# A change to a kernel

A Trainium2 kernel in raw Bass for eight cores. Each change is traced through the code before it is run; then its result is given, and at the end why.

## The inputs

The reference program's inputs, by name, type and shape, before any split over the cores:

~~~text
L0_attn_x: float32 [16, 2048, 1024]
L0_attn_past_kv: float32 [16, 64, 64]
L0_attn_W_qkv: float32 [1024, 3072]
L0_attn_gn_weight: float32 [16]
L0_attn_gn_bias: float32 [16]
L0_ffn_Wq: float32 [1024, 2560]
L0_ffn_Wkv: float32 [1024, 5120]
L0_ffn_Ws: float32 [1024, 40]
L0_ffn_Wd: float32 [1024, 40]
L0_ffn_Wo: float32 [64, 5120]
~~~

## The kernel

This version passes the check below. Parts that the changes do not touch are left out, as marked.

~~~python
import numpy as np
import ml_dtypes
import concourse.bass as bass
import concourse.mybir as mybir
from concourse.alu_op_type import AluOpType as OP
from concourse.bass_utils import run_bass_kernel_spmd
from contextlib import ExitStack
F32 = mybir.dt.float32
BF16 = mybir.dt.bfloat16
AF = mybir.ActivationFunctionType
AX = mybir.AxisListType
NB = 2
T = 2048
C = 1024
NT = 16
NCT = 8
NH = 16
NP = 8
EF = 5
NPF = 4
NPAIR = 8
EPS = 1e-5
MARGIN = 1.01
CHUNKS = (
    ((0, 0, 512),),
    ((0, 512, 640), (1, 0, 384)),
    ((1, 384, 640), (2, 0, 256)),
    ((2, 256, 640), (3, 0, 128)),
    ((3, 128, 640),),
)
SEMS = (
    "c0", "const", "pkvz", "pkvd", "pkv", "mbz", "wsd", "whl", "wlow", "dg0", "dg1",
    "xl0", "xl1", "xl2", "bs", "lst", "lnl", "rstd", "nrm", "th0", "th1", "tl0", "tl1",
    "wB0", "wB1", "pj", "qk", "vv", "qg", "kt", "kd", "st", "sm", "um", "rec", "mb", "ro", "re", "rs", "rst0", "rst1",
    "gnv", "gnr", "gna", "gnw", "rrl", "tm", "xb", "x1", "xst0", "xst1", "xst2", "hic", "lo", "lge", "gc", "gat",
    "wF0", "wF1", "wF2", "gt", "ac", "su", "qt0", "qt1", "sq", "mx", "gm", "ga", "gd", "bc", "vo",
    "sg", "ex", "pv", "rl", "oe", "wo", "woz", "zp", "ze", "xr0", "xr1", "yv", "yo0", "yo1",
)
def make_consts():
    c = {}
    c["c_identb"] = np.eye(128, dtype=np.float32).astype(ml_dtypes.bfloat16)
    gamma = 1.0 - 2.0 ** (-5.0 - np.arange(NH, dtype=np.float64))
# ... lines 43 to 75 left out
    def step(name, i):
        next(S[name][i], None)
    def rest(name, i):
        for _ in S[name][i]:
            pass
    for t in range(NT):
        for _ in range(3):
# ... lines 83 to 118 left out
    for A in range(NPAIR):
# ... lines 120 to 141 left out
def build():
    nc = bass.Bass("TRN2", target_bir_lowering=False)
    d = {}
    d["x"] = nc.dram_tensor("x", [NB, T, C], F32, kind="ExternalInput").ap()
    d["Wqkv"] = nc.dram_tensor("Wqkv", [C, 3 * C], F32, kind="ExternalInput").ap()
    d["pkv"] = nc.dram_tensor("pkv", [NP, 128, 64], F32, kind="ExternalInput").ap()
    d["gnw"] = nc.dram_tensor("gnw", [NH], F32, kind="ExternalInput").ap()
    d["gnb"] = nc.dram_tensor("gnb", [NH], F32, kind="ExternalInput").ap()
    d["Wq"] = nc.dram_tensor("Wq", [C, 2560], F32, kind="ExternalInput").ap()
    d["Wkv"] = nc.dram_tensor("Wkv", [C, 5120], F32, kind="ExternalInput").ap()
    d["Wswd"] = nc.dram_tensor("Wswd", [C, 80], F32, kind="ExternalInput").ap()
    d["Wo"] = nc.dram_tensor("Wo", [320, 1024], F32, kind="ExternalInput").ap()
    for k, v in make_consts().items():
        dt = BF16 if v.dtype == ml_dtypes.bfloat16 else F32
        d[k] = nc.dram_tensor(k, list(v.shape), dt, kind="ExternalInput").ap()
    d["y"] = nc.dram_tensor("y", [NB, T, C], F32, kind="ExternalOutput").ap()
    x1d = nc.dram_tensor("x1d", [NB, T, C], F32).ap()
    rd = nc.dram_tensor("rd", [NB, T, C], BF16).ap()
    with ExitStack() as top:
        def sb(st, name, shape, dt):
            return st.enter_context(nc.sbuf_tensor(name, shape, dt))
# ... lines 163 to 166 left out
        e2 = sb(top, "e2", [128, 128], BF16)
        two = sb(top, "two", [2, 130], F32)
        cols = sb(top, "cols", [128, 8], F32)
        gnwB = sb(top, "gnwB", [128, NH], F32)
        gnbB = sb(top, "gnbB", [128, NH], F32)
        whi = sb(top, "whi", [128, 8 * 80], BF16)
        wlo = sb(top, "wlo", [128, 8 * 80], BF16)
        gates_f = [sb(top, f"gatesf{i}", [128, NT * 80], F32) for i in range(2)]
        wsdf = gates_f[1]
        mask_b = [sb(top, f"maskb{i}", [128, NT * 80], BF16) for i in range(2)]
        mv = sb(top, "mv", [128, 2 * NT], F32)
        lnv = sb(top, "lnv", [128, NT], F32)
        rstd = sb(top, "rstd", [128, NT], F32)
        st12 = sb(top, "st12", [128, 12], F32)
        gnst = sb(top, "gnst", [128, 32 * 6], F32)
        gnc = sb(top, "gnc", [128, 48], F32)
        nm = sb(top, "nm", [2, 16], F32)
        bias = sb(top, "bias", [128, 4], F32)
        rl = sb(top, "rl", [128, 8], F32)
        sq = sb(top, "sq", [128, 512], BF16)
        acc = [sb(top, f"acc{i}", [128, 256], F32) for i in range(2)]
        qs = [sb(top, f"qs{i}", [128, 512], BF16) for i in range(2)]
        xn = [sb(top, f"xn{i}", [128, NCT * T], BF16) for i in range(2)]
        wF = [sb(top, f"wF{i}", [128, 8 * 640], BF16) for i in range(2)]
        with ExitStack() as p4:
            qT = [sb(p4, "qT0", [128, T], BF16)]
            kT = [sb(p4, "kT0", [128, T], BF16)]
            va = [sb(p4, "va0", [128, 32 * 65], BF16)]
            prod = [sb(p4, f"prod{i}", [128, 1280], BF16) for i in range(3)]
            wF.append(sb(p4, "wF2", [128, 8 * 640], BF16))
            qT.append(sb(p4, "qT1", [128, T], BF16))
            kT.append(sb(p4, "kT1", [128, T], BF16))
            va.append(sb(p4, "va1", [128, 32 * 65], BF16))
            P = [[sb(p4, f"P{i}{j}", [128, 512], BF16) for j in range(2)] for i in range(4)]
            o_all = sb(p4, "oall", [128, NT * 512], BF16)
            with ExitStack() as p3:
                xs = [sb(p3, f"xs{i}", [128, C], F32) for i in range(3)]
                tmp = sb(p3, "tmp", [128, C], F32)
                hi = [sb(p3, f"hi{i}", [128, C], BF16) for i in range(2)]
                lo = sb(p3, "lo", [128, C], BF16)
                xlT = [sb(p3, f"xlT{i}", [128, C], BF16) for i in range(2)]
                rr = sb(p3, "rr", [128, C], BF16)
                ge = sb(p3, "ge", [128, 320], F32)
                gs = sb(p3, "gs", [128, 320], F32)
                gcnt = sb(p3, "gcnt", [128, 320], F32)
                gcmp = ge
            with ExitStack() as p5:
                wo = sb(p5, "wo", [128, 3 * 1024], BF16)
                x1s = [sb(p5, f"x1s{i}", [128, C], F32) for i in range(2)]
                zprod = [sb(p5, f"zp{i}", [128, 8 * 320 + 64], BF16) for i in range(2)]
                zT = [sb(p5, f"zT{i}", [128, 384], BF16) for i in range(2)]
        with ExitStack() as p2:
            qB = [sb(p2, "qB0", [128, T], BF16)]
            kB = [sb(p2, "kB0", [128, T], BF16)]
            vB = [sb(p2, "vB0", [128, T], BF16)]
# ... lines 222 to 237 left out
            pkvb = sb(p2, "pkvb", [128, NP * 128], BF16)
        PJ = [top.enter_context(nc.psum_tensor(f"PJ{i}", [128, 512], F32)) for i in range(3)]
        RB = top.enter_context(nc.psum_tensor("RB", [128, 512], F32))
        SP_ = [top.enter_context(nc.psum_tensor(f"S{i}", [128, 512], F32)) for i in range(2)]
        SR = [SP_[0], SP_[1], RB, PJ[2]]
        with ExitStack() as ps1:
            TPB = ps1.enter_context(nc.psum_tensor("TPB", [128, 2048], BF16))
        with ExitStack() as ps2:
            UP = [ps2.enter_context(nc.psum_tensor(f"U{i}", [128, 512], F32)) for i in range(2)]
        s = {n: top.enter_context(nc.semaphore("s_" + n)) for n in SEMS}
        NCONST = 8
        def hi_landed(eng, n):
            eng.wait_ge(s[f"th{n % 2}"], 16 * (n // 2 + 1))
        def lo_landed(eng, m):
            eng.wait_ge(s[f"tl{m % 2}"], 16 * (m // 2 + 1))
        def x_landed(eng, n):
            eng.wait_ge(s[f"xl{n % 3}"], 16 * (n // 3 + 1))
        def x1_stored(eng, last):
            for k in range(3):
                count = sum(1 for n in range(32, last + 1) if n % 3 == k)
                if count:
                    eng.wait_ge(s[f"xst{k}"], 16 * count)
        def retention_over(eng):
            eng.wait_ge(s["re"], 64)
            eng.wait_ge(s["rs"], 64)
            eng.wait_ge(s["rst0"], 16 * 32)
            eng.wait_ge(s["rst1"], 16 * 32)
        def pair_free(eng, A):
            if A == 1:
                retention_over(eng)
            elif A >= 2:
                eng.wait_ge(s["pv"], (A - 1) * 64)
        def row_tile(n):
            return d["x"][n // 16 % 2, n % 16 * 128:(n % 16 + 1) * 128, :]
        def blocks(q):
            if q == 0:
                return [(kind, blk) for blk in range(4) for kind in range(3)]
            return [(kind, blk) for kind in range(3) for blk in range(4)]
        def pj_ring(width):
            n = 0
            while True:
                yield n + 1, PJ[n % width[0]]
                n += 1
        def sync_program(sy):
            def load_x(n):
                sy.dma_start(out=xs[n % 3][:, :], in_=row_tile(n)).then_inc(s[f"xl{n % 3}"], 16)
            def decay(q):
                p = q % NP
                sy.dma_start(out=dm[q % 2][:, :], in_=d["c_dmask"][:, p * 256:(p + 1) * 256]).then_inc(s[f"dg{q % 2}"], 16)
                sy.dma_start(out=gq[q % 2][:, :], in_=d["c_gq"][:, p * 128:(p + 1) * 128]).then_inc(s[f"dg{q % 2}"], 16)
            def transpose_hi(n):
                b, t = n // 16 % 2, n % 16
                sy.dma_start_transpose(out=xn[b].ap().rearrange("p (a t) -> p a t", a=NCT)[:, :, t * 128:(t + 1) * 128],
                                       in_=hi[n % 2][:, :]).then_inc(s[f"th{n % 2}"], 16)
            def ln1(b):
                for t in range(NT):
                    n = b * 16 + t
                    yield
                    yield
                    sy.wait_ge(s["nrm"], n + 1)
                    if n + 3 < 34:
                        load_x(n + 3)
                    transpose_hi(n)
                    yield
            def qkv(q):
                yield
            def ret(q):
                def store(g):
                    k = q * 4 + g
                    sy.wait_ge(s["re"], k + 1)
                    sy.dma_start(out=rd[q // NP, g * 512:(g + 1) * 512, q % NP * 128:(q % NP + 1) * 128].rearrange(
                        "(c t) j -> t c j", c=4), in_=rst[k % 2].ap().rearrange("p (c j) -> p c j", c=4)).then_inc(
                            s[f"rst{k % 2}"], 16)
# ... lines 311 to 330 left out
            def load_r(m):
                sy.dma_start(out=rr[:, :], in_=rd[m // 16, m % 16 * 128:(m % 16 + 1) * 128, :]).then_inc(s["rrl"], 16)
            def gn(b):
                if b:
                    sy.wait_ge(s["tm"], 16 * b)
                sy.wait_ge(s["rst0"], 16 * 16 * (b + 1))
                sy.wait_ge(s["rst1"], 16 * 16 * (b + 1))
                load_r(b * 16)
                yield
# ... lines 340 to 365 left out
            def proj(A):
                p = A % NPF
                for g in range(12):
                    for c in range(5):
                        if c == 1 and 1 <= g <= 8:
                            u = g - 1
                            v = A * 8 + u
                            kind, w = u // 4, u % 4
                            sy.wait_ge(s["su"], A * 24 + 2 * u + 2)
                            if w == 0:
                                pair_free(sy, A)
                            sy.dma_start_transpose(
                                out=(kT if kind else qT)[p % 2][:, w * 512:(w + 1) * 512].rearrange("p (a t) -> p a t", a=4),
                                in_=qs[v % 2][:, :]).then_inc(s[f"qt{v % 2}"], 16)
                        yield
            def att(A):
                yield
            def out(b):
                def store_y(t):
                    sy.wait_ge(s["yv"], (b * 16 + t + 1) * 2)
                    sy.dma_start(out=d["y"][b, t * 128:(t + 1) * 128, :], in_=x1s[t % 2][:, :]).then_inc(
                        s[f"yo{t % 2}"], 16)
                x1_stored(sy, 63)
                sy.wait_ge(s["lo"], 32)
                for i in range(NT + 2):
# ... lines 391 to 399 left out
                    yield
            sy.dma_start(out=cols[:, :], in_=d["c_cols"]).then_inc(s["c0"], 16)
            for n in range(3):
                load_x(n)
# ... lines 404 to 415 left out
        def gpsimd_program(g):
            def weights_b(q):
                p = q % NP
                for kind in range(3):
                    g.dma_start(out=wB[q % 2][:, kind * 1024:(kind + 1) * 1024].rearrange("p (a j) -> p a j", a=8),
                                in_=d["Wqkv"].rearrange("(a p) j -> p a j", p=128)[
                                    :, :, kind * C + p * 128:kind * C + (p + 1) * 128]).then_inc(s[f"wB{q % 2}"], 16)
            def weights_f(i):
                p, kind = i // 3 % NPF, i % 3
                w = d["Wq"] if kind == 0 else d["Wkv"]
                c0 = p * 640 + (2560 if kind == 2 else 0)
                g.dma_start(out=wF[kind].ap().rearrange("p (a j) -> p a j", a=8),
                            in_=w.rearrange("(a p) j -> p a j", p=128)[:, :, c0:c0 + 640]).then_inc(s[f"wF{kind}"], 16)
            def ln1(b):
                yield
            def qkv(q):
                if q + 1 < 2 * NP:
                    if q:
                        g.wait_ge(s["vv"], q * 4)
                    weights_b(q + 1)
                yield
            def ret(q):
# ... lines 438 to 440 left out
                for blk in range(4):
# ... lines 442 to 447 left out
                    g.tensor_tensor(out=qg[:, c0:c0 + 512].rearrange("p (c t) -> p c t", c=4),
                                    in0=qB[q % 2][:, c0:c0 + 512].rearrange("p (c t) -> p c t", c=4),
                                    in1=gq[q % 2].ap().unsqueeze(1).to_broadcast([128, 4, 128]),
                                    op=OP.mult).then_inc(s["qg"], 1)
                    yield
            def gn(b):
                yield
            def prep(b):
                def x_plus_bias(m):
                    n = 32 + m
                    x_landed(g, n)
                    x3 = xs[n % 3].ap().rearrange("p (h j) -> p h j", h=NH)
                    g.tensor_tensor(out=x3, in0=x3, in1=gnc[:, 32:48].unsqueeze(2).to_broadcast([128, NH, 64]),
                                    op=OP.add).then_inc(s["xb"], 1)
                g.wait_ge(s["gnw"], b + 1)
                x_plus_bias(b * 16)
                for t in range(NT):
                    m = b * 16 + t
                    g.wait_ge(s["rrl"], 16 * (m + 1))
                    if m:
                        g.wait_ge(s["lo"], m)
                    g.tensor_tensor(out=tmp.ap().rearrange("p (h j) -> p h j", h=NH),
                                    in0=rr.ap().rearrange("p (h j) -> p h j", h=NH),
                                    in1=gnc[:, 16:32].unsqueeze(2).to_broadcast([128, NH, 64]),
                                    op=OP.mult).then_inc(s["tm"], 1)
                    for _ in range(4):
                        yield
                    if t + 1 < NT:
                        x_plus_bias(m + 1)
                    yield
                    g.wait_ge(s["hic"], m + 1)
                    if m:
                        lo_landed(g, m - 1)
                    g.tensor_tensor(out=lo[:, :], in0=tmp[:, :], in1=hi[m % 2][:, :], op=OP.subtract).then_inc(s["lo"], 1)
                    yield
            def proj(A):
                p = A % NPF
                def expert_sum(c):
                    gc = A * 24 + c
                    u, half = c // 2, c % 2
                    kind, w = u // 4, u % 4
                    v = A * 8 + u
                    pr = prod[gc % 3].ap().rearrange("p (k h e j) -> p k h e j", k=2, e=EF, h=2)
                    a4, b4 = (z.ap().rearrange("p (k h j) -> p k h j", k=2, h=2) for z in acc)
                    g.wait_ge(s["gt"], A * 96 + 4 * c + 4)
                    if gc:
                        g.wait_ge(s["su"], gc)
                    g.tensor_tensor(out=a4, in0=pr[:, :, :, 0], in1=pr[:, :, :, 1], op=OP.add).then_inc(s["ac"], 1)
                    g.tensor_tensor(out=b4, in0=pr[:, :, :, 2], in1=pr[:, :, :, 3], op=OP.add).then_inc(s["ac"], 1)
                    g.wait_ge(s["ac"], 3 * gc + 2)
                    g.tensor_tensor(out=a4, in0=a4, in1=b4, op=OP.add).then_inc(s["ac"], 1)
                    g.wait_ge(s["ac"], 3 * gc + 3)
                    if kind < 2:
                        if half == 0 and v >= 2:
                            g.wait_ge(s[f"qt{v % 2}"], 16 * (v // 2))
                        dst = qs[v % 2][:, half * 256:(half + 1) * 256].rearrange("p (k h j) -> p k h j", k=2, h=2)
                    else:
                        if w == 0 and half == 0:
                            pair_free(g, A)
                        k0 = w * 4 + half * 2
                        dst = va[p % 2].ap().rearrange("p (k h j) -> p k h j", h=2, j=65)[:, k0:k0 + 2, :, 0:64]
                    g.tensor_tensor(out=dst, in0=a4, in1=pr[:, :, :, 4], op=OP.add).then_inc(s["su"], 1)
                if A == NPF:
                    x1_stored(g, 63)
                    g.wait_ge(s["lo"], 32)
                    for c in range(3):
                        n = 128 if c < 2 else 64
                        g.dma_start(out=wo[0:n, c * 1024:(c + 1) * 1024],
                                    in_=d["Wo"][c * 128:c * 128 + n, :]).then_inc(s["wo"], 16)
                for r in range(12):
                    i = A * 3 + r // 4
                    for c in range(5):
                        if r % 4 == 0 and c == 0 and i + 2 < 3 * NPAIR:
                            if i:
                                g.wait_ge(s["gt"], 32 * i)
                            else:
                                g.wait_ge(s["um"], 32)
                                g.wait_ge(s["vv"], 64)
                            weights_f(i + 2)
                        if c == 0 and r:
                            expert_sum(2 * r - 1)
                        if c == 3:
                            expert_sum(2 * r)
                        yield
                expert_sum(23)
            def att(A):
                yield
            def out(b):
                yield
# ... lines 537 to 552 left out
            def bank(signal, reads=1):
                k = n_pj[0] % width[0]
                if holder[k] is not None:
                    te.wait_ge(s[holder[k][0]], holder[k][1])
                n_pj[0] += 1
                filled[signal] = filled.get(signal, 0) + reads
                holder[k] = (signal, filled[signal])
                return PJ[k]
            def ln1(b):
                yield
# ... lines 563 to 592 left out
                def scores(g):
                    if q * 4 + g:
                        te.wait_ge(s["sm"], (q * 4 + g) * 2)
                    for c in range(4):
                        t0 = (g * 4 + c) * 128
                        for hh in range(2):
                            mm = te.matmul(SP_[hh][:, c * 128:(c + 1) * 128], kb[hh * 64:hh * 64 + 64, t0:t0 + 128],
                                           qb[hh * 64:hh * 64 + 64, t0:t0 + 128], start=True, stop=True)
                    mm.then_inc(s["st"], 1)
# ... lines 602 to 653 left out
            def gn(b):
                yield
                te.wait_ge(s["gnv"], b * 5 + 3)
                te.matmul(bank("gnr")[:, 0:2], meanm[:, :], gnc[:, 0:2], start=True, stop=True).then_inc(s["pj"], 1)
                yield
# ... lines 659 to 680 left out
            def proj(A):
                b = A // NPF
                def chunk(r, c):
                    kind, w = r // 4, r % 4
                    if w == 0 and c == 0:
                        te.wait_ge(s[f"wF{kind}"], 16 * (A + 1))
                    ps = bank("gt", len(CHUNKS[c]))
                    o = 0
                    for i, c0, c1 in CHUNKS[c]:
                        t = w * 4 + i
                        for a in range(NCT):
                            mm = te.matmul(ps[:, o:o + c1 - c0], xn[b][:, a * T + t * 128:a * T + (t + 1) * 128],
                                           wF[kind][:, a * 640 + c0:a * 640 + c1], start=(a == 0), stop=(a == NCT - 1))
                        o += c1 - c0
                    mm.then_inc(s["pj"], 1)
                for r in range(12):
                    for c in range(5):
                        chunk(r, c)
                        if c == 1 and 2 <= r <= 9:
                            te.wait_ge(s["sq"], A * 8 + r - 1)
                            te.matmul(bank("mx")[:, :], e2[:, :], sq[:, :], start=True, stop=True).then_inc(s["pj"], 1)
                        if r == 10 and c == 2:
                            te.wait_ge(s["gd"], A + 1)
                            te.matmul(bank("bc")[:, 0:2], two[:, 0:128], nm[:, 14:16], start=True,
                                      stop=True).then_inc(s["pj"], 1)
                        yield
            def att(A):
                p = A % NPF
                qt, kt_, v_ = qT[p % 2], kT[p % 2], va[p % 2]
                te.wait_ge(s["qt0"], 64 * (A + 1))
                te.wait_ge(s["qt1"], 64 * (A + 1))
                te.wait_ge(s["su"], (A + 1) * 24)
                te.wait_ge(s["vo"], A + 1)
                if A == 0:
                    te.wait_ge(s["rec"], 240)
                    te.wait_ge(s["sm"], 128)
                    te.wait_ge(s["re"], 64)
                    te.wait_ge(s[holder[2][0]], holder[2][1])
                    width[0] = 2
                for e in range(66):
                    for f in ((e, e + 1) if e % 2 == 0 and e < 64 else ()):
                        ib, j = f // 16, f % 16
                        for hh in range(2):
                            si = (A * 64 + f) * 2 + hh
                            if si >= 4:
                                te.wait_ge(s["ex"], si - 3)
                            te.matmul(SR[si % 4][:, :], kt_[hh * 64:hh * 64 + 64, j * 128:(j + 1) * 128],
                                      qt[hh * 64:hh * 64 + 64, ib * 512:(ib + 1) * 512], start=True,
                                      stop=True).then_inc(s["sg"], 1)
                    for f in ((e - 3, e - 2) if e % 2 == 1 and e >= 3 else ()):
                        ib, j = f // 16, f % 16
                        te.wait_ge(s["ex"], (A * 64 + f) * 2 + 2)
                        if j == 0 and A * 4 + ib:
                            te.wait_ge(s["oe"], (A * 4 + ib) * 2)
                        for hh in range(2):
                            for i4 in range(4):
                                mm = te.matmul(UP[hh][:, i4 * 65:(i4 + 1) * 65],
                                               P[f % 4][hh][:, i4 * 128:(i4 + 1) * 128],
                                               v_[:, (j * 2 + hh) * 65:(j * 2 + hh + 1) * 65],
                                               start=(j == 0 and i4 == 0), stop=(j == 15 and i4 == 3))
                        mm.then_inc(s["pv"], 1)
                    yield
# ... lines 743 to 771 left out
        def vector_program(v):
# ... lines 773 to 775 left out
            def own():
                n_gc[0] += 1
                v.wait_ge(s["gc"], n_gc[0])
            def stats(n, t):
                x_ = xs[n % 3]
                if n:
                    v.wait_ge(s["lst"], n)
                for half in range(2):
                    ins = v.bn_stats(out=st12[:, half * 6:(half + 1) * 6], in_=x_[:, half * 512:(half + 1) * 512])
                ins.then_inc(s["bs"], 1)
                v.wait_ge(s["bs"], n + 1)
                v.bn_aggr(out=mv[:, 2 * t:2 * t + 2], in_=st12[:, :]).then_inc(s["lst"], 1)
# ... lines 788 to 803 left out
            def qkv(q):
                for kind, blk in blocks(q):
                    next(ring)
                    yield
            def ret(q):
                p = q % NP
                def scores(g):
                    v.wait_ge(s["st"], q * 4 + g + 1)
                    if q * 4 + g >= 2:
                        v.wait_ge(s["ro"], q * 4 + g - 1)
                    for hh in range(2):
                        v.tensor_tensor(out=sd[g % 2][:, hh * 512:(hh + 1) * 512].rearrange("p (c t) -> p c t", c=4),
                                        in0=SP_[hh].ap().rearrange("p (c t) -> p c t", c=4),
                                        in1=dm[q % 2][:, hh * 128:(hh + 1) * 128].unsqueeze(1).to_broadcast([128, 4, 128]),
                                        op=OP.mult).then_inc(s["sm"], 1)
                def out_stats(g):
                    v.wait_ge(s["re"], q * 4 + g + 1)
                    v.bn_stats(out=gnst[:, (p * 4 + g) * 6:(p * 4 + g + 1) * 6], in_=rst[g % 2][:, :]).then_inc(s["rs"], 1)
# ... lines 822 to 826 left out
                if q == 1:
# ... lines 828 to 830 left out
                    v.scalar_tensor_tensor(out=wlo[:, :], in0=whi[:, :], scalar=-1.0, in1=wsdf[:, 0:640], op0=OP.mult,
                                           op1=OP.add).then_inc(s["wlow"], 1)
                yield
                v.wait_ge(s[f"dg{q % 2}"], 32 * (q // 2 + 1))
# ... lines 835 to 838 left out
                for c in range(15):
# ... lines 840 to 844 left out
                    else:
                        v.wait_ge(s["rec"], q * 15 + c)
                        v.scalar_tensor_tensor(out=Mf[:, c * 64:(c + 1) * 64], in0=Mf[:, (c - 1) * 64:c * 64],
                                               scalar=g128[:, p:p + 1], in1=u_, op0=OP.mult,
                                               op1=OP.add).then_inc(s["rec"], 1)
                yield
                scores(1)
# ... lines 852 to 865 left out
            def gn(b):
# ... lines 867 to 874 left out
                v.scalar_tensor_tensor(out=gnc[:, 1:2], in0=gnc[:, 2:3], scalar=gnc[:, 2:3], in1=gnc[:, 3:4],
                                       op0=OP.mult, op1=OP.add).then_inc(s["gnv"], 1)
                yield
                n, ps = next(ring)
# ... lines 879 to 881 left out
                v.scalar_tensor_tensor(out=gnc[:, 6:7], in0=gnc[:, 4:5], scalar=gnc[:, 4:5], in1=gnc[:, 5:6],
                                       op0=OP.mult, op1=OP.subtract).then_inc(s["gnv"], 1)
                yield
                yield
                v.wait_ge(s["gna"], b * 2 + 2)
                v.tensor_scalar(out=gnc[:, 16:32], in0=gnwB[:, :], scalar1=gnc[:, 8:9], scalar2=None,
                                op0=OP.mult).then_inc(s["gnv"], 1)
                v.wait_ge(s["gnv"], g0 + 5)
                v.tensor_scalar(out=gnc[:, 32:48], in0=gnc[:, 16:32], scalar1=gnc[:, 4:5], scalar2=-1.0,
                                op0=OP.mult, op1=OP.mult).then_inc(s["gc"], 1)
                own()
                v.tensor_tensor(out=gnc[:, 32:48], in0=gnc[:, 32:48], in1=gnbB[:, :], op=OP.add).then_inc(s["gnw"], 1)
                yield
            def gates(b, w):
                def part(buf, lo_, dl):
                    return buf.ap().rearrange("p (g e) -> p g e", e=EF)[:, :, lo_:lo_ + EF - dl]
                v.wait_ge(s["lge"], (b * 4 + w + 1) * 4)
                v.tensor_scalar(out=ge[:, :], in0=ge[:, :], scalar1=1.0, scalar2=None, op0=OP.add).then_inc(s["gc"], 1)
                own()
                v.reciprocal(out=gs[:, :], in_=ge[:, :])
                v.tensor_copy(out=gcnt.ap().rearrange("p (g e) -> p g e", e=EF),
                              in_=cols[:, 3:8].unsqueeze(1).to_broadcast([128, 64, EF])).then_inc(s["gc"], 1)
                own()
                yield
                for dl in range(1, EF):
                    v.tensor_tensor(out=part(gcmp, 0, dl), in0=part(gs, dl, dl), in1=part(gs, 0, dl),
                                    op=OP.is_gt).then_inc(s["gc"], 1)
                    own()
                    v.tensor_tensor(out=part(gcnt, 0, dl), in0=part(gcnt, 0, dl), in1=part(gcmp, 0, dl),
                                    op=OP.add).then_inc(s["gc"], 1)
                    own()
                    v.tensor_tensor(out=part(gcnt, dl, dl), in0=part(gcnt, dl, dl), in1=part(gcmp, 0, dl),
                                    op=OP.subtract).then_inc(s["gc"], 1)
                    own()
                    if dl < EF - 1:
                        yield
                v.tensor_scalar(out=mask_b[b][:, w * 320:(w + 1) * 320], in0=gcnt[:, :], scalar1=3.0, scalar2=None,
                                op0=OP.is_lt).then_inc(s["gc"], 1)
                own()
                v.tensor_tensor(out=gates_f[b][:, w * 320:(w + 1) * 320], in0=gs[:, :],
                                in1=mask_b[b][:, w * 320:(w + 1) * 320], op=OP.mult).then_inc(s["gat"], 1)
                yield
            def prep(b):
                gate = iter(())
                for t in range(NT + 2):
                    m = b * 16 + t
                    n = 32 + m
                    next(gate, None)
                    yield
                    next(gate, None)
                    if t < NT:
                        v.wait_ge(s["tm"], m + 1)
                        v.wait_ge(s["xb"], m + 1)
                        v.tensor_tensor(out=xs[n % 3][:, :], in0=xs[n % 3][:, :], in1=tmp[:, :],
                                        op=OP.add).then_inc(s["x1"], 1)
                    yield
                    next(gate, None)
                    if t < NT:
                        v.wait_ge(s["x1"], m + 1)
                        stats(n, t)
                    yield
                    next(gate, None)
                    if t < NT:
                        v.wait_ge(s["rstd"], n + 1)
                        v.tensor_scalar(out=tmp[:, :], in0=xs[n % 3][:, :], scalar1=mv[:, 2 * t:2 * t + 1],
                                        scalar2=rstd[:, t:t + 1], op0=OP.subtract, op1=OP.mult).then_inc(s["nrm"], 1)
                    yield
                    if t > NT:
                        return
                    if t:
                        next(ring)
                    yield
                    if t and t % 4 == 0:
                        gate = gates(b, t // 4 - 1)
                        next(gate)
                    yield
            def proj(A):
                b, p = A // NPF, A % NPF
                pair_free(v, A)
                if A == 0:
                    v.wait_ge(s["ro"], 60)
                    v.wait_ge(s["gat"], 4)
                v.memset(va[p % 2].ap().rearrange("p (g j) -> p g j", j=65)[:, :, 64:65], 1.0).then_inc(s["vo"], 1)
                if A == NPF:
                    v.wait_ge(s["gat"], 8)
                for r in range(12):
                    kind, w = r // 4, r % 4
                    for c in range(5):
                        n, ps = next(ring)
                        v.wait_ge(s["pj"], n)
                        o = 0
                        for i, c0, c1 in CHUNKS[c]:
                            gc = A * 24 + 2 * r + i // 2
                            if c0 == 0 and i % 2 == 0 and gc >= 3:
                                v.wait_ge(s["su"], gc - 2)
                            k0 = (w * 4 + i) * 80 + (40 if kind == 0 else 0) + 2 * p * EF + c0 // 64
                            gate = gates_f[b][:, k0:k0 + (c1 - c0) // 64].unsqueeze(2).to_broadcast([128, (c1 - c0) // 64, 64])
                            v.tensor_tensor(
                                out=prod[gc % 3][:, i % 2 * 640 + c0:i % 2 * 640 + c1].rearrange("p (e j) -> p e j", j=64),
                                in0=ps[:, o:o + c1 - c0].rearrange("p (e j) -> p e j", j=64), in1=gate,
                                op=OP.mult).then_inc(s["gt"], 1)
                            o += c1 - c0
                        if c == 1 and 2 <= r <= 9:
                            u = r - 2
                            n, ps = next(ring)
                            v.wait_ge(s["pj"], n)
                            v.tensor_reduce(out=nm[:, u:u + 1], in_=ps[0:2, :], axis=AX.X, op=OP.max).then_inc(s["mx"], 1)
                            if u == 7:
                                v.wait_ge(s["mx"], A * 8 + 8)
                                v.tensor_reduce(out=nm[:, 8:10], in_=nm[:, 0:8].rearrange("p (q w) -> p q w", q=2),
                                                axis=AX.X, op=OP.max).then_inc(s["gm"], 1)
                                v.wait_ge(s["gm"], 2 * A + 1)
                                v.tensor_tensor(out=nm[:, 10:11], in0=nm[:, 8:9], in1=nm[:, 9:10],
                                                op=OP.mult).then_inc(s["gm"], 1)
                        if r == 10 and c == 0:
                            v.wait_ge(s["ga"], 2 * A + 2)
                            v.tensor_scalar(out=nm[:, 14:16], in0=two[:, 128:130], scalar1=nm[:, 12:13], scalar2=None,
                                            op0=OP.mult).then_inc(s["gd"], 1)
                        if r == 10 and c == 2:
                            next(ring)
                        yield
            def att(A):
                p = A % NPF
                width[0] = 2
                for e in range(66):
                    if e % 16 == 1 and e > 1:
                        ib = e // 16 - 1
                        v.wait_ge(s["pv"], A * 64 + e - 1)
                        for hh in range(2):
                            v.reciprocal(out=rl[:, hh * 4:hh * 4 + 4],
                                         in_=UP[hh][:, 0:260].rearrange("p (i j) -> p i j", j=65)[:, :, 64]).then_inc(
                                             s["rl"], 1)
                        v.wait_ge(s["rl"], 2 * (A * 4 + ib + 1))
                        o4 = o_all.ap().rearrange("p (t h j) -> p t h j", t=NT, h=8)
                        for hh in range(2):
                            v.tensor_tensor(out=o4[:, ib * 4:ib * 4 + 4, 2 * p + hh, :],
                                            in0=UP[hh][:, 0:260].rearrange("p (i j) -> p i j", j=65)[:, :, 0:64],
                                            in1=rl[:, hh * 4:hh * 4 + 4].unsqueeze(2).to_broadcast([128, 4, 64]),
                                            op=OP.mult).then_inc(s["oe"], 1)
                    yield
            def out(b):
                if b == 0:
# ... lines 1024 to 1027 left out
                    v.wait_ge(s["lge"], 32)
                    v.wait_ge(s["lo"], 32)
                    x1_stored(v, 63)
                    v.memset(wo[64:128, 2 * 1024:3 * 1024], 0.0).then_inc(s["woz"], 1)
# ... lines 1032 to 1034 left out
                for i in range(NT + 2):
                    for half in range(2):
                        if i < NT:
# ... lines 1038 to 1043 left out
                            v.tensor_tensor(out=z4, in0=o3.unsqueeze(2).to_broadcast([128, 4, EF, 64]),
                                            in1=m3.unsqueeze(3).to_broadcast([128, 4, EF, 64]),
                                            op=OP.mult).then_inc(s["zp"], 1)
                        if i >= 2:
                            t = i - 2
# ... lines 1049 to 1052 left out
                            v.tensor_tensor(out=x1s[t % 2][:, half * 512:(half + 1) * 512],
                                            in0=x1s[t % 2][:, half * 512:(half + 1) * 512],
                                            in1=ps[:, :], op=OP.add).then_inc(s["yv"], 1)
                        yield
                    if 1 <= i <= NT:
# ... lines 1058 to 1067 left out
        def scalar_program(sc):
            width = [3]
            ring = pj_ring(width)
            def inverse_std(n, t):
                sc.wait_ge(s["lst"], n + 1)
                sc.activation(out=lnv[:, t:t + 1], in_=mv[:, 2 * t + 1:2 * t + 2], func=AF.Ln, bias=cols[:, 0:1],
                              scale=1.0).then_inc(s["lnl"], 1)
                sc.wait_ge(s["lnl"], n + 1)
                sc.activation(out=rstd[:, t:t + 1], in_=lnv[:, t:t + 1], func=AF.Exp, scale=-0.5).then_inc(s["rstd"], 1)
            def ln1(b):
                inverse_std(b * 16, 0)
                for t in range(NT):
                    if t + 1 < NT:
                        inverse_std(b * 16 + t + 1, t + 1)
                    yield
                    yield
                    yield
            def qkv(q):
                for kind, blk in blocks(q):
                    n, ps = next(ring)
                    sc.wait_ge(s["pj"], n)
                    sc.copy(out=(qB, kB, vB)[kind][q % 2][:, blk * 512:(blk + 1) * 512],
                            in_=ps[:, :]).then_inc(s["vv" if kind == 2 else "qk"], 1)
                    yield
            def ret(q):
                def evict(g):
                    k = q * 4 + g
                    sc.wait_ge(s["ro"], k + 1)
                    if k >= 2:
                        sc.wait_ge(s["rs"], k - 1)
                        sc.wait_ge(s[f"rst{k % 2}"], 16 * (k // 2))
                    sc.copy(out=rst[k % 2][:, :], in_=RB[:, :]).then_inc(s["re"], 1)
                if q == 0:
                    sc.wait_ge(s["const"], 16 * NCONST)
                for u in range(2):
                    sc.wait_ge(s["kt"], q * 2 + u + 1)
                    for hh in range(2):
                        sc.activation(out=kd[:, u * 1024:(u + 1) * 1024].rearrange("p (c h j) -> p c h j", c=8, h=2)[:, :, hh],
                                      in_=TPB[:, u * 1024:(u + 1) * 1024].rearrange("p (c h j) -> p c h j", c=8, h=2)[:, :, hh],
                                      func=AF.Copy, scale=kdec[:, 2 * (q % NP) + hh:2 * (q % NP) + hh + 1]).then_inc(s["kd"], 1)
                yield
                yield
# ... lines 1110 to 1133 left out
            def gn(b):
                yield
                next(ring)
                yield
                sc.wait_ge(s["gnv"], b * 5 + 4)
                sc.activation(out=gnc[:, 7:8], in_=gnc[:, 6:7], func=AF.Ln, bias=cols[:, 0:1],
                              scale=-1.0).then_inc(s["gna"], 1)
                sc.wait_ge(s["gna"], b * 2 + 1)
                sc.activation(out=gnc[:, 8:9], in_=gnc[:, 7:8], func=AF.Exp, scale=-0.5).then_inc(s["gna"], 1)
                yield
            def prep(b):
                for t in range(NT + 1):
                    m = b * 16 + t
                    n = 32 + m
                    yield
                    yield
                    if t < NT:
                        inverse_std(n, t)
                    yield
                    yield
                    if t < NT:
                        sc.wait_ge(s["nrm"], n + 1)
                        hi_landed(sc, n - 2)
                        sc.copy(out=hi[n % 2][:, :], in_=tmp[:, :]).then_inc(s["hic"], 1)
                    if t:
                        k, ps = next(ring)
                        sc.wait_ge(s["pj"], k)
                        if (t - 1) % 4 == 0:
                            sc.wait_ge(s["gat"], b * 4 + (t - 1) // 4)
                        sc.activation(out=ge[:, (t - 1) % 4 * 80:((t - 1) % 4 + 1) * 80], in_=ps[:, 0:80], func=AF.Exp,
                                      scale=-1.0).then_inc(s["lge"], 1)
                    yield
                    yield
            def proj(A):
                p = A % NPF
                for r in range(12):
                    for c in range(5):
                        next(ring)
                        if c == 0 and 2 <= r <= 9:
                            u = r - 2
                            z = A * 8 + u
                            kind, w = u // 4, u % 4
                            sc.wait_ge(s[f"qt{z % 2}"], 16 * (z // 2 + 1))
                            if z:
                                sc.wait_ge(s["mx"], z)
                            sc.activation(out=sq[:, :], in_=(kT if kind else qT)[p % 2][:, w * 512:(w + 1) * 512],
                                          func=AF.Square).then_inc(s["sq"], 1)
                        if c == 1 and 2 <= r <= 9:
                            next(ring)
                        if r == 9 and c == 4:
                            sc.wait_ge(s["gm"], 2 * A + 2)
                            sc.activation(out=nm[:, 11:12], in_=nm[:, 10:11], func=AF.Ln, bias=cols[0:2, 1:2],
                                          scale=1.0).then_inc(s["ga"], 1)
                            sc.wait_ge(s["ga"], 2 * A + 1)
                            sc.activation(out=nm[:, 12:13], in_=nm[:, 11:12], func=AF.Exp, bias=cols[0:2, 2:3],
                                          scale=0.5).then_inc(s["ga"], 1)
                        if r == 10 and c == 2:
                            n, ps = next(ring)
                            sc.wait_ge(s["pj"], n)
                            sc.copy(out=bias[:, 2 * (p % 2):2 * (p % 2) + 2], in_=ps[:, 0:2]).then_inc(s["bc"], 1)
                        yield
            def att(A):
                p = A % NPF
                sc.wait_ge(s["bc"], A + 1)
                if A == 0:
                    retention_over(sc)
                width[0] = 2
                for e in range(66):
                    for f in ((e, e + 1) if e % 2 == 0 and e < 64 else ()):
                        k = A * 64 + f
                        for hh in range(2):
                            sc.wait_ge(s["sg"], 2 * k + hh + 1)
                            if hh == 0 and k >= 4:
                                sc.wait_ge(s["pv"], k - 3)
                            sc.activation(out=P[f % 4][hh][:, :], in_=SR[(2 * k + hh) % 4][:, :], func=AF.Exp,
                                          bias=bias[:, 2 * (p % 2) + hh:2 * (p % 2) + hh + 1],
                                          scale=0.125).then_inc(s["ex"], 1)
                    yield
            def out(b):
                for i in range(NT + 2):
                    for half in range(2):
                        if i >= 2:
                            next(ring)
                        yield
                    if 1 <= i <= NT:
                        next(ring)
                    yield
# ... lines 1221 to 1259 left out
~~~

## The check

Each version is built for the chip and then run in the instruction-level simulator with its race detector on. The run must end, and the outputs must be finite and agree with the reference within bounds. A version can fail by a data race, a semaphore race, a deadlock, NaN or inf, wrong values, a read of memory that it has not written, or a refusal by the build. The simulator fills memory that was never written with NaN and refuses most reads of bytes that still belong to an earlier tile.

## Change 1, to the kernel above

~~~diff
--- before.py
+++ after.py
@@ -30,7 +30,7 @@
 )
 SEMS = (
     "c0", "const", "pkvz", "pkvd", "pkv", "mbz", "wsd", "whl", "wlow", "dg0", "dg1",
-    "xl0", "xl1", "xl2", "bs", "lst", "lnl", "rstd", "nrm", "th0", "th1", "tl0", "tl1",
+    "xl0", "xl1", "xl2", "bs", "lst", "lnl", "rstd", "nrs", "nmr", "nrm", "th0", "th1", "tl0", "tl1",
     "wB0", "wB1", "pj", "qk", "vv", "qg", "kt", "kd", "st", "sm", "um", "rec", "mb", "ro", "re", "rs", "rst0", "rst1",
     "gnv", "gnr", "gna", "gnw", "rrl", "tm", "xb", "x1", "xst0", "xst1", "xst2", "hic", "lo", "lge", "gc", "gat",
     "wF0", "wF1", "wF2", "gt", "ac", "su", "qt0", "qt1", "sq", "mx", "gm", "ga", "gd", "bc", "vo",
@@ -173,10 +173,13 @@
         wlo = sb(top, "wlo", [128, 8 * 80], BF16)
         gates_f = [sb(top, f"gatesf{i}", [128, NT * 80], F32) for i in range(2)]
         wsdf = gates_f[1]
+        norm0 = gates_f[1][:, 0:1024]
         mask_b = [sb(top, f"maskb{i}", [128, NT * 80], BF16) for i in range(2)]
         mv = sb(top, "mv", [128, 2 * NT], F32)
         lnv = sb(top, "lnv", [128, NT], F32)
         rstd = sb(top, "rstd", [128, NT], F32)
+        nrs = sb(top, "nrs", [128, 2], F32)
+        nmr = sb(top, "nmr", [128, 2], F32)
         st12 = sb(top, "st12", [128, 12], F32)
         gnst = sb(top, "gnst", [128, 32 * 6], F32)
         gnc = sb(top, "gnc", [128, 48], F32)
@@ -206,10 +209,9 @@
                 lo = sb(p3, "lo", [128, C], BF16)
                 xlT = [sb(p3, f"xlT{i}", [128, C], BF16) for i in range(2)]
                 rr = sb(p3, "rr", [128, C], BF16)
-                ge = sb(p3, "ge", [128, 320], F32)
+                ge = [sb(p3, f"ge{i}", [128, 320], F32) for i in range(2)]
                 gs = sb(p3, "gs", [128, 320], F32)
-                gcnt = sb(p3, "gcnt", [128, 320], F32)
-                gcmp = ge
+                gcnt = sb(p3, "gcnt", [128, 320], BF16)
             with ExitStack() as p5:
                 wo = sb(p5, "wo", [128, 3 * 1024], BF16)
                 x1s = [sb(p5, f"x1s{i}", [128, C], F32) for i in range(2)]
@@ -464,8 +466,10 @@
                 for t in range(NT):
                     m = b * 16 + t
                     g.wait_ge(s["rrl"], 16 * (m + 1))
-                    if m:
+                    if b:
                         g.wait_ge(s["lo"], m)
+                    elif m:
+                        g.wait_ge(s["x1"], m)
                     g.tensor_tensor(out=tmp.ap().rearrange("p (h j) -> p h j", h=NH),
                                     in0=rr.ap().rearrange("p (h j) -> p h j", h=NH),
                                     in1=gnc[:, 16:32].unsqueeze(2).to_broadcast([128, NH, 64]),
@@ -475,10 +479,11 @@
                     if t + 1 < NT:
                         x_plus_bias(m + 1)
                     yield
-                    g.wait_ge(s["hic"], m + 1)
+                    g.wait_ge(s["nrm"], 32 + m + 1)
                     if m:
                         lo_landed(g, m - 1)
-                    g.tensor_tensor(out=lo[:, :], in0=tmp[:, :], in1=hi[m % 2][:, :], op=OP.subtract).then_inc(s["lo"], 1)
+                    g.tensor_tensor(out=lo[:, :], in0=(tmp[:, :] if b else norm0), in1=hi[m % 2][:, :],
+                                    op=OP.subtract).then_inc(s["lo"], 1)
                     yield
             def proj(A):
                 p = A % NPF
@@ -896,21 +901,27 @@
                 def part(buf, lo_, dl):
                     return buf.ap().rearrange("p (g e) -> p g e", e=EF)[:, :, lo_:lo_ + EF - dl]
                 v.wait_ge(s["lge"], (b * 4 + w + 1) * 4)
-                v.tensor_scalar(out=ge[:, :], in0=ge[:, :], scalar1=1.0, scalar2=None, op0=OP.add).then_inc(s["gc"], 1)
+                if b and w == 0:
+                    v.wait_ge(s["lo"], 16)
+                v.tensor_tensor(out=ge[w % 2][:, :], in0=ge[w % 2][:, :], in1=cols[:, 4:5].to_broadcast([128, 320]),
+                                op=OP.add).then_inc(s["gc"], 1)
                 own()
-                v.reciprocal(out=gs[:, :], in_=ge[:, :])
+                yield
+                v.reciprocal(out=gs[:, 0:160], in_=ge[w % 2][:, 0:160])
+                yield
+                v.reciprocal(out=gs[:, 160:320], in_=ge[w % 2][:, 160:320])
                 v.tensor_copy(out=gcnt.ap().rearrange("p (g e) -> p g e", e=EF),
                               in_=cols[:, 3:8].unsqueeze(1).to_broadcast([128, 64, EF])).then_inc(s["gc"], 1)
                 own()
                 yield
                 for dl in range(1, EF):
-                    v.tensor_tensor(out=part(gcmp, 0, dl), in0=part(gs, dl, dl), in1=part(gs, 0, dl),
+                    v.tensor_tensor(out=part(ge[w % 2], 0, dl), in0=part(gs, dl, dl), in1=part(gs, 0, dl),
                                     op=OP.is_gt).then_inc(s["gc"], 1)
                     own()
-                    v.tensor_tensor(out=part(gcnt, 0, dl), in0=part(gcnt, 0, dl), in1=part(gcmp, 0, dl),
+                    v.tensor_tensor(out=part(gcnt, 0, dl), in0=part(gcnt, 0, dl), in1=part(ge[w % 2], 0, dl),
                                     op=OP.add).then_inc(s["gc"], 1)
                     own()
-                    v.tensor_tensor(out=part(gcnt, dl, dl), in0=part(gcnt, dl, dl), in1=part(gcmp, 0, dl),
+                    v.tensor_tensor(out=part(gcnt, dl, dl), in0=part(gcnt, dl, dl), in1=part(ge[w % 2], 0, dl),
                                     op=OP.subtract).then_inc(s["gc"], 1)
                     own()
                     if dl < EF - 1:
@@ -928,33 +939,28 @@
                     n = 32 + m
                     next(gate, None)
                     yield
-                    next(gate, None)
                     if t < NT:
                         v.wait_ge(s["tm"], m + 1)
                         v.wait_ge(s["xb"], m + 1)
                         v.tensor_tensor(out=xs[n % 3][:, :], in0=xs[n % 3][:, :], in1=tmp[:, :],
                                         op=OP.add).then_inc(s["x1"], 1)
                     yield
-                    next(gate, None)
                     if t < NT:
                         v.wait_ge(s["x1"], m + 1)
                         stats(n, t)
                     yield
                     next(gate, None)
-                    if t < NT:
-                        v.wait_ge(s["rstd"], n + 1)
-                        v.tensor_scalar(out=tmp[:, :], in0=xs[n % 3][:, :], scalar1=mv[:, 2 * t:2 * t + 1],
-                                        scalar2=rstd[:, t:t + 1], op0=OP.subtract, op1=OP.mult).then_inc(s["nrm"], 1)
-                    yield
-                    if t > NT:
-                        return
-                    if t:
+                    yield
+                    next(gate, None)
+                    if t and t <= NT:
                         next(ring)
                     yield
-                    if t and t % 4 == 0:
+                    if t and t % 4 == 0 and t <= NT:
                         gate = gates(b, t // 4 - 1)
-                        next(gate)
-                    yield
+                    next(gate, None)
+                    yield
+                for _ in gate:
+                    pass
             def proj(A):
                 b, p = A // NPF, A % NPF
                 pair_free(v, A)
@@ -1149,18 +1155,31 @@
                     yield
                     if t < NT:
                         inverse_std(n, t)
-                    yield
+                        sc.wait_ge(s["rstd"], n + 1)
+                        sc.activation(out=nrs[:, m % 2:m % 2 + 1], in_=rstd[:, t:t + 1], func=AF.Copy,
+                                      scale=-1.0).then_inc(s["nrs"], 1)
+                        sc.wait_ge(s["nrs"], m + 1)
+                        sc.activation(out=nmr[:, m % 2:m % 2 + 1], in_=mv[:, 2 * t:2 * t + 1], func=AF.Copy,
+                                      scale=nrs[:, m % 2:m % 2 + 1]).then_inc(s["nmr"], 1)
                     yield
                     if t < NT:
-                        sc.wait_ge(s["nrm"], n + 1)
+                        sc.wait_ge(s["nmr"], m + 1)
                         hi_landed(sc, n - 2)
-                        sc.copy(out=hi[n % 2][:, :], in_=tmp[:, :]).then_inc(s["hic"], 1)
+                        sc.activation(out=hi[n % 2][:, :], in_=xs[n % 3][:, :], func=AF.Identity,
+                                      bias=nmr[:, m % 2:m % 2 + 1], scale=rstd[:, t:t + 1]).then_inc(s["hic"], 1)
+                    yield
+                    if t < NT:
+                        if m:
+                            sc.wait_ge(s["lo"], m)
+                        sc.activation(out=(tmp[:, :] if b else norm0), in_=xs[n % 3][:, :], func=AF.Identity,
+                                      bias=nmr[:, m % 2:m % 2 + 1], scale=rstd[:, t:t + 1]).then_inc(s["nrm"], 1)
                     if t:
                         k, ps = next(ring)
                         sc.wait_ge(s["pj"], k)
-                        if (t - 1) % 4 == 0:
-                            sc.wait_ge(s["gat"], b * 4 + (t - 1) // 4)
-                        sc.activation(out=ge[:, (t - 1) % 4 * 80:((t - 1) % 4 + 1) * 80], in_=ps[:, 0:80], func=AF.Exp,
+                        w = (t - 1) // 4
+                        if (t - 1) % 4 == 0 and b * 4 + w >= 2:
+                            sc.wait_ge(s["gat"], b * 4 + w - 1)
+                        sc.activation(out=ge[w % 2][:, (t - 1) % 4 * 80:((t - 1) % 4 + 1) * 80], in_=ps[:, 0:80], func=AF.Exp,
                                       scale=-1.0).then_inc(s["lge"], 1)
                     yield
                     yield
~~~

### Trace

1. Hunks.
 - `SEMS`: adds `nrs`, `nmr`.
 - Buffers: `norm0 = gates_f[1][:, 0:1024]` (an alias), and `nrs` and `nmr` as [128, 2] F32.
 - p3: `ge` becomes two buffers, `gcnt` becomes BF16, and `gcmp` goes.
 - gpsimd `prep`: at b = 0 `tmp` is guarded by `x1`; `lo` waits `nrm` and reads `norm0` at b = 0.
 - `gates`: new `lo` wait at b = 1; the add becomes `tensor_tensor` with `cols[:, 4:5]`; the reciprocal is halved; yields are added.
 - vector `prep`: normalisation removed, gate steps moved, a drain added.
 - scalar `prep`: makes `nrs`, `nmr`, `hi`, the normalised rows and `ge[w % 2]`.

2. Space.
 - Old `ge + gs + gcnt` = 3840 bytes; new 2560 + 1280 + 640 = 4480.
 - Printed top tensors without `nrs`/`nmr` sum to 111368, p4 to 67200, and p3 to 28672 + 4480 = 33152. That is 211720, and 211736 with the new pair.
 - The SBUF page gives about 208 KiB usable, about 212,800 bytes, so about 1,100 remain.
 - Lines 163 to 166 are left out. Names used but not printed as allocated include the bf16 identity (256), `meanm` (512 if F32), `kdec` (64) and `g128` (32), 864 in all. About 230 bytes stay, enough for small padding. It fits on that reading; BF16 `gcnt` makes the difference.
 - p5 is 26368 bytes, below the offset 28672 of `ge`, so it does not meet the enlarged part.

3. Does `norm0` collide with `wsdf` or the gates?
 - `wlow` reads `wsdf` on the vector engine at q = 1. The first `norm0` write follows the scalar wait `lst >= 33`, raised by a later vector instruction, so that read is over.
 - `gates_f[1]` is written only in `gates(1, w)`. At w = 0 it waits `lo >= 16`; `lo` 16 needs `nrm` 48, the last b = 0 write, and is itself the last read of `norm0`. Closed by `v.wait_ge(s["lo"], 16)`.
 - `proj` with b = 0 reads `gates_f[0]`.

4. `norm0` reuse. Scalar at m waits `lo >= m`, so `lo` of m - 1 has read it. m = 0: nothing earlier. m = 7: `lo >= 7`. m = 15: `lo >= 15`. Gpsimd `lo` of m waits `nrm >= 33 + m`, exactly that row's write. No cycle: `nrm` m needs `lo` m - 1, which needs `nrm` m - 1.

5. `tmp`.
 - At b = 0 the only reader is the vector add, and gpsimd waits `x1 >= m`, so m = 1 waits for row 0's add. Sound.
 - At m = 16 gpsimd waits `lo >= 16`, which implies row 15's add through `lst`, `rstd` and `nrm`.
 - At b = 1 scalar writes `tmp` after `lst >= n + 1`. `stats` waited `x1 >= m + 1`, so the add has finished reading. The next gpsimd write waits `lo >= m`.

6. Is `hi` overwritten while gpsimd still reads it? `hi[m % 2]` was last read by `lo` of m - 2. At b = 0 the old chain through `tm` no longer waits for `lo`. But scalar, one trip earlier, waited `lo >= m - 1` before `nrm` m - 1, and its queue is in order, so row m - 2 is finished. For m = 2 the wait was `lo >= 1`. `hi_landed(sc, n - 2)` covers the transpose. The reader now waits `nrm` rather than `hic`; `nrm` comes later on the same strict FIFO engine, so its completion covers `hi`.

7. `xs` readers. `hi` and `nrm` read `xs[n % 3]` on ScalarE after the add, through `lst`. The refill in sync `prep` lies in left-out lines 340 to 365. If it hangs on `nrm`, as `ln1` does, it follows the last scalar read. Were it guarded only by `hic`, it could overtake `nrm`, which now comes second. The printed lines do not decide this. For phase 5, `wo` over `xs` waits `lo >= 32`, hence `nrm` 64.

8. Scalar operands. `nrs` waits `rstd >= n + 1`, `nmr` waits `nrs >= m + 1`, and `hi` waits `nmr >= m + 1`; all three are raised once per row, 32 in total. Copy with a pointer scale is already used with `kdec`; the ScalarE page allows [128, 1] pointer bias and scale. Value: x·rstd + (-mean·rstd), the same normalised row. `hi` and `nrm` use identical operands, so the difference is the bf16 remainder.

9. `mv` is now read by scalar in `nmr`. The b = 1 `bn_aggr` overwrites `mv` column t after `x1` 17, which needs `tm` 17, then `lo` 16, then `nrm` 48, so all b = 0 reads are over.

10. `ge` double buffer. Global window k = 4b + w waits `gat >= k - 1` from k = 2. k = 2 waits for window 0, the former user of `ge[0]`. k = 4 (b = 1, w = 0) waits 3, which is window 2, also `ge[0]`. k = 7 waits 6, window 5, `ge[1]`. Right each time. `gcmp` work in `ge[w % 2]` ends before that window's `gat`.

11. `gates` steps. Seven calls bring `gat`: add; half; half and copy; dl 1; dl 2; dl 3; dl 4 with mask. The window created at t = 4 takes call 1 there, calls 2 to 5 at t = 5, and calls 6 and 7 at t = 6, before the next creation at t = 8. The last, at t = 16, gets 2 to 5 at t = 17 and the rest from `for _ in gate`. No yield stands between an increment of `gc` and its `own()`, so the count keeps step. The `own()` after the copy also covers the two reciprocals, which are earlier on the FIFO.

12. Does the drain get issued? It follows the last yield, so the driver must exhaust the generator; lines 83 to 118 are left out. Gpsimd `proj` likewise ends with `expert_sum(23)` after its last yield, and `rest` exists for such tails. Nothing printed shows it being missed.

13. Values. Ranks are integers no larger than 8 in magnitude, exact in BF16. The rank start in `cols[:, 3:8]` must rise by one per expert, and with threshold 3.0 for three kept it is 0 to 4, so column 4 holds 1.0. `make_consts` is left out, so this is inferred from the use.

14. Ring and order. Vector `next(ring)` runs for t = 1 to 16 in the fifth slot as before; scalar keeps six yields with its ring step in the fifth slot. Scalar at t = 4 raises `lge` in slot five, and vector waits in slot six. `nrm` already depended on `lo` through `tm`, so no new cycle appears.

15. Weighing. No printed line gives a fault. The riskiest new access is the scalar's `norm0` write into `gates_f[1]`, closed by `sc.wait_ge(s["lo"], m)` and `v.wait_ge(s["lo"], 16)`. What remains is the unseen `xs` refill (a race if it waits on `hic` alone), the unseen drain, and the narrow space. The forecast is a pass.

Verdict before the run: it passes the check (chance of passing: 77 in 100).

### Result

The version passed the check. It also gave the right result on a Trainium2 chip.

## Why change 1 passed

A near version read memory that it had not written, or went out of bounds:

~~~text
RuntimeError: Attempt to read data for sbuf tensor pkvb (id: 102) accessed memory that's potentially conflicting with
  - oall (line 162, 
~~~

From that version to this one:

~~~diff
--- before.py
+++ after.py
@@ -174,4 +174,5 @@
         gates_f = [sb(top, f"gatesf{i}", [128, NT * 80], F32) for i in range(2)]
         wsdf = gates_f[1]
+        norm0 = gates_f[1][:, 0:1024]
         mask_b = [sb(top, f"maskb{i}", [128, NT * 80], BF16) for i in range(2)]
         mv = sb(top, "mv", [128, 2 * NT], F32)
@@ -202,5 +203,4 @@
             P = [[sb(p4, f"P{i}{j}", [128, 512], BF16) for j in range(2)] for i in range(4)]
             o_all = sb(p4, "oall", [128, NT * 512], BF16)
-            o_end = o_all[:, 6144:8192].bitcast(F32)
             with ExitStack() as p3:
                 xs = [sb(p3, f"xs{i}", [128, C], F32) for i in range(3)]
@@ -483,5 +483,5 @@
                     if m:
                         lo_landed(g, m - 1)
-                    g.tensor_tensor(out=lo[:, :], in0=(tmp[:, :] if b else o_end), in1=hi[m % 2][:, :],
+                    g.tensor_tensor(out=lo[:, :], in0=(tmp[:, :] if b else norm0), in1=hi[m % 2][:, :],
                                     op=OP.subtract).then_inc(s["lo"], 1)
                     yield
@@ -902,4 +902,6 @@
                     return buf.ap().rearrange("p (g e) -> p g e", e=EF)[:, :, lo_:lo_ + EF - dl]
                 v.wait_ge(s["lge"], (b * 4 + w + 1) * 4)
+                if b and w == 0:
+                    v.wait_ge(s["lo"], 16)
                 v.tensor_tensor(out=ge[w % 2][:, :], in0=ge[w % 2][:, :], in1=cols[:, 4:5].to_broadcast([128, 320]),
                                 op=OP.add).then_inc(s["gc"], 1)
@@ -1008,6 +1010,4 @@
                 p = A % NPF
                 width[0] = 2
-                if A == 0:
-                    v.wait_ge(s["lo"], 16)
                 for e in range(66):
                     if e % 16 == 1 and e > 1:
@@ -1172,5 +1172,5 @@
                         if m:
                             sc.wait_ge(s["lo"], m)
-                        sc.activation(out=(tmp[:, :] if b else o_end), in_=xs[n % 3][:, :], func=AF.Identity,
+                        sc.activation(out=(tmp[:, :] if b else norm0), in_=xs[n % 3][:, :], func=AF.Identity,
                                       bias=nmr[:, m % 2:m % 2 + 1], scale=rstd[:, t:t + 1]).then_inc(s["nrm"], 1)
                     if t:
~~~

`norm0` could most easily have broken over who else owns its bytes. The near version used `o_end = o_all[:, 6144:8192].bitcast(F32)`. `o_all` stands in `p4`, and `p2` is opened after `p4` closes, so the two share bytes. The message says a read of `pkvb`, a `p2` tensor, met memory conflicting with `oall`. As shown, it names no instructions. The only write to `o_all` that the repair takes away is the scalar `nrm` write into `o_end` for batch 0, so that write claimed bytes that were still to be read as `pkvb`; those reads are in left-out lines.

The deciding rule is the check's, and the message shows it at work: in most reads, bytes that still belong to one tensor may not be read as another's.

`norm0 = gates_f[1][:, 0:1024]` lies in `top`, which no phase overlays. Its other users are ordered. `wlow` reads `wsdf` at `q == 1`, and the first `norm0` write follows `lst >= 33`, raised by a later vector instruction. The second batch's gates wait at `if b and w == 0: v.wait_ge(s["lo"], 16)`; the sixteenth `lo` is the last `norm0` read. Between rows `sc.wait_ge(s["lo"], m)` guards reuse. The version passed the simulator and gave the right result on the chip.

The trace in hindsight. Step 3 decided it, ordering the `wlow` read before `norm0` and the second batch's gates after it; step 4 closed reuse between rows. Step 3's "written only in `gates(1, w)`" is too narrow: left-out lines must fill the same bytes as `wsdf` before `wlow` reads them, which is earlier still and does no harm. Neither mentions `p2`, the overlay that broke the near version. Step 8 is false of `rstd`, the first of the three semaphores that it names as waited on: "all three are raised once per row, 32 in total". `rstd` is also raised in `ln1`, so it ends at 64; only `nrs` and `nmr` end at 32. The wait `rstd >= n + 1` with n = 32 + m still holds. Recounted and right: 211736 bytes (step 2), seven gate calls (step 11) and the `gat` waits (step 10). Steps 2, 7, 12 and 13 rested on left-out lines. The pass settles that the space fits, that no race on `xs` was reported, and that the gate drain and column 4 do their work.

To carry over. When a scratch row is placed in an existing buffer, check which nested allocation scopes share its bytes as well as the buffer's own readers. Here a `top` buffer was safe where a `p4` one met a live `p2` tensor.
